# A change to a kernel

A Trainium2 kernel in raw Bass. Each change is traced through the code before it is run; then its result is given, and at the end why.

## The inputs

From the reference program:

~~~python
kernel_name = 'mk_early_fusion_embed_d1_tok_img768_r4_804004'
~~~

The reference program's inputs, by name, type and shape:

~~~text
x: float32 [64, 3, 64, 64]
x_txt: int32 [64, 77]
mask_BS_i1_0: int32 [64, 77]
pos_BS: int32 [64, 77]
mask_BS_i0_1: int32 [64, 77]
itok_BS_0_3: int32 [64, 77]
itok_BS_0_9: int32 [64, 77]
L0_tok_W: float32 [192, 768]
L0_tok_b: float32 [192]
L0_txt_W_word: float32 [30522, 192]
L0_txt_W_type: float32 [2, 192]
L0_txt_W_pos: float32 [128, 192]
L0_txt_W_match_ent: float32 [2, 192]
L0_txt_W_sf_ent: float32 [4, 192]
L0_txt_W_match_tok: float32 [2, 192]
L0_txt_W_sf_tok: float32 [4, 192]
L0_txt_W_etype: float32 [10, 192]
L0_txt_W_atype_ent: float32 [2, 192]
L0_txt_W_amatch: float32 [4, 192]
L0_txt_ln_gamma: float32 [192]
L0_txt_ln_beta: float32 [192]
L0_attn_w_qkv: float32 [192, 768]
L0_attn_temp: float32 [12, 1]
L0_attn_w_out: float32 [768, 192]
L0_attn_b_out: float32 [192]
L0_ffn_P: float32 [8, 192, 16]
L0_ffn_C: float32 [8, 64, 16]
L0_ffn_W1: float32 [8, 64, 16, 32]
L0_ffn_b1: float32 [8, 64, 32]
L0_ffn_W2: float32 [8, 64, 32, 16]
L0_ffn_b2: float32 [8, 64, 16]
L0_ffn_G1: float32 [128, 64]
L0_ffn_g1b: float32 [64]
L0_ffn_G2: float32 [64, 192]
L0_ffn_g2b: float32 [192]
~~~

## The kernel

This version passes the check below. Parts that the changes do not touch are left out, as marked.

~~~python
from contextlib import ExitStack
import numpy as np
import concourse.bass as bass
from concourse import mybir
from concourse.alu_op_type import AluOpType as ALU
ACT = mybir.ActivationFunctionType
AX = mybir.AxisListType
F32 = mybir.dt.float32
BF16 = mybir.dt.bfloat16
I32 = mybir.dt.int32
B = 64
NI, NT = 16, 77
N = NI + NT
TOK = B * N
D = 192
D1 = D - 128
KIN = 768
KC = KIN // 128
JJ = 11
TT = 112
SMALL = 26
HEADS, DH = 12, 64
INNER = HEADS * DH
CH = INNER // 128
UB = 4
UT = UB * N
ST = 124
SUB = UT // ST
UNITS = B // UB
S, R, M, H, G = 8, 16, 64, 32, 64
E = S * M
TN = 496
TILES = TOK // TN
TSUB = TN // ST
EB, KH = M // 16, H // 8
PAIRS = S // 2
BLOCKS = 2 * EB
QUADS = BLOCKS * PAIRS
ZP = [0, 0, 0, 1, 1, 2]
WP = [0, 1, 2, 0, 1, 0]
ZROWS = 6 * R + 3
SENTINEL = -3.0e38
ARENA = 38000
CHOSEN = 3.0e38
EPS_TXT, EPS_LN = 1e-12, 1e-5
OUT1_AT, OUT2_AT = 8, (11, 13)
def wait(eng, sem, value):
    if isinstance(value, int) and value <= 0:
        return
    eng.wait_ge(sem, value)
def build(nc, t):
    with ExitStack() as ctx:
        def sem(name):
            return ctx.enter_context(nc.semaphore(name))
        def sb(name, shape, dt=F32):
            return ctx.enter_context(nc.sbuf_tensor(name, shape, dt))
        h0 = nc.dram_tensor("h0_scratch", (TOK, D), F32, kind="Internal").ap()
        h1d = nc.dram_tensor("h1_scratch", (TOK, D), F32, kind="Internal").ap()
        zq = nc.dram_tensor("z_parts", (3, S * R, TOK), BF16, kind="Internal").ap()
        bq = nc.dram_tensor("bias_codes", (S * R, TOK), F32, kind="Internal").ap()
        gq = nc.dram_tensor("gate_parts", (3, E, TOK), BF16, kind="Internal").ap()
# ... lines 62 to 64 left out
        b2p = sb("b2_pad", [128, PAIRS, 3, 32], BF16)
# ... lines 66 to 69 left out
        arena = sb("arena", [128, ARENA])
        class Carver:
            def __init__(self):
                self.at = 0
# ... lines 74 to 86 left out
        banks = [ctx.enter_context(nc.psum_tensor(f"bank{i}", [128, 512], F32)) for i in range(2)]
        pair0 = ctx.enter_context(nc.psum_tensor("pair0", [128, 2, 512], F32))
        pair1 = ctx.enter_context(nc.psum_tensor("pair1", [128, 2, 512], F32))
        banks += [ctx.enter_context(nc.psum_tensor(f"bank{i}", [128, 512], F32)) for i in range(6, 8)]
# ... lines 91 to 128 left out
        c2 = Carver()
        wq0, wq1 = c2(128, [INNER]), c2(D1, [INNER])
        wout = c2(128, [CH, D])
        bout = c2(1, [D])
        ones2 = c2(1, [ST])
        tempc = c2(128, [1])
        maskh = c2(128, [CH, HEADS])
        headsel = c2(128, [UB, CH, 128])
        pz0, pz1 = c2(128, [128]), c2(D1, [128])
        cbd = c2(128, [E])
        mh2 = c2(ST, [SUB])
        x0 = c2(ST, [SUB, D])
        xr = c2(ST, [SUB, D])
        st = {k: c2(ST, [SUB, 6]) for k in "AG"}
        mv = {k: c2(ST, [SUB, 2]) for k in "AG"}
        ve = {k: c2(ST, [SUB]) for k in "AG"}
        rs = {k: c2(ST, [SUB]) for k in "AG"}
        xn = {k: c2(ST, [SUB, D]) for k in "AG"}
# ... lines 147 to 149 left out
        wsq = c2(128, [CH, UT])
        wpi = c2(128, [CH, UT])
        w2pi = c2(128, [CH, UT])
        n2 = c2(128, [CH, UB])
# ... lines 154 to 158 left out
        pe_ = c2(128, [N])
        psm = c2(128, [1])
        prc = c2(128, [1])
        pi = c2(128, [N + 1])
        pss = c2(128, [1])
        pse = c2(128, [1])
        rsc = c2(128, [CH, UB])
        dots = c2(128, [CH, UB])
        dsc = c2(128, [CH, UB])
        dmi = c2(128, [CH, UB])
        natt = c2(128, [CH, UB])
        h1 = c2(ST, [SUB, D])
# ... lines 171 to 184 left out
        gh = c2(128, [3, 4, UT], BF16)
        bt = c2(128, [UT])
# ... lines 187 to 212 left out
        s_w2l = sem("attention_weights_loaded")
        s_c2 = sem("attention_constants")
        s_c2d = sem("attention_constants_dve")
        s_x0, s_xr = sem("x0_loaded"), sem("residual_loaded")
        s_st = {k: sem(f"stats_{k}") for k in "AG"}
        s_mv = {k: sem(f"moments_{k}") for k in "AG"}
        s_ve = {k: sem(f"var_eps_{k}") for k in "AG"}
        s_rs = {k: sem(f"rstd_{k}") for k in "AG"}
        s_xn = {k: sem(f"normed_{k}") for k in "AG"}
        s_tp = {k: sem(f"transposed_{k}") for k in "AG"}
        s_xt_ = {k: sem(f"xT_copied_{k}") for k in "AG"}
        s_wp = sem("w_product")
        s_wv, s_wsq = sem("w_copied"), sem("w_squared")
        s_n2, s_nm, s_inv, s_L = sem("norms_summed"), sem("norms_floored"), sem("norms_inverted"), sem("head_weights")
        s_lg, s_lt, s_lm, s_pe = sem("logits"), sem("logits_tempered"), sem("logits_max"), sem("logits_exp")
        s_pr, s_pi, s_ps, s_pse, s_pix = (sem("pi_recip"), sem("pi_made"), sem("pi_sum"), sem("pi_sum_eps"),
                                          sem("pi_complete"))
        s_pb = sem("pi_spread")
        s_wpi, s_rsc = sem("w_pi"), sem("pi_scale_copied")
        s_w2pi = sem("w2_pi")
        s_dt, s_ds, s_dm, s_na = sem("dots_summed"), sem("dots_scaled"), sem("dots_negated"), sem("neg_attn")
        s_o, s_hp, s_h1, s_h1d = sem("attended"), sem("out_product"), sem("h1_ready"), sem("h1_stored")
# ... lines 235 to 238 left out
        s_sd, s_se, s_gu, s_gs, s_gr, s_gg = (sem("scores_shifted"), sem("scores_exp"), sem("gates_raw"),
                                              sem("gates_summed"), sem("gates_recip"), sem("gates_ready"))
        s_gt, s_g1, s_grr, s_g2, s_g3, s_gd = (sem("gates_transposed"), sem("gate_part1"), sem("gate_rest"),
                                               sem("gate_part2"), sem("gate_part3"), sem("gates_stored"))
# ... lines 243 to 250 left out
        def wait_apart(eng, *waits):
            held = [(sm, v if isinstance(v, int) else eng.to_reg(v)) for sm, v in waits]
            if any(not isinstance(v, int) for _, v in held):
                eng.wait_ge(s_const, 1)
            for sm, v in held:
                wait(eng, sm, v)
        gate_banks, code_bank, out_bank = banks[0:2], banks[3], banks[2]
        def gt_bank(s):
            return (banks[0], banks[1], pair1[:, 1])[s]
        def chunk(s, block, k):
            return (s * EB + block) * KH + k
# ... lines 262 to 271 left out
        s_bp, s_bt, s_bd, s_bl = (sem("bias_product"), sem("bias_copied"), sem("bias_stored"),
                                  sem("bias_loaded"))
        s_cb = sem("bias_added")
        def stage1_over(eng):
            wait(eng, s_todma[0], 64 * 6)
            wait(eng, s_todma[1], 64 * 5)
            wait(eng, s_idma[0], 16 * 4)
            wait(eng, s_idma[1], 16 * 4)
            wait(eng, s_stack, 16 * 9)
            wait(eng, s_split, 5)
            wait(eng, s_b2s, 10)
        def has(u):
            return not isinstance(u, int) or 0 <= u < UNITS
        def stage2_over(eng):
            wait(eng, s_h1d, 16 * UNITS)
            wait(eng, s_zd, 48 * UNITS)
            wait(eng, s_gd, 48 * UNITS)
            wait(eng, s_bd, 16 * UNITS)
        block = ctx.enter_context(nc.Block())
        @block.sync
        def _(sp):
# ... lines 293 to 327 left out
            stage1_over(sp)
            sp.dma_start(wq0, t["w_qkv"][0:128]).then_inc(s_w2l, 16)
            sp.dma_start(wq1, t["w_qkv"][128:D]).then_inc(s_w2l, 16)
            sp.dma_start(wout, t["w_out"].rearrange("(c p) e -> p c e", p=128)).then_inc(s_w2l, 16)
            sp.dma_start(bout, t["b_out"]).then_inc(s_w2l, 16)
            sp.dma_start(pz0, t["pz"][0:128]).then_inc(s_w2l, 16)
            sp.dma_start(pz1, t["pz"][128:D]).then_inc(s_w2l, 16)
            wait_apart(sp, (s_c2d, 1))
            for b in range(UB):
                sp.dma_start(tempc[32 * b:32 * b + HEADS], t["temp"]).then_inc(s_w2l, 16)
            for s in range(S):
                sp.dma_start(cbd[R * s:R * s + R, M * s:M * s + M], t["ct"][R * s:R * s + R]).then_inc(s_w2l, 16)
            def load_x0(u):
                wait_apart(sp, (s_xn["A"], u))
                sp.dma_start(x0, h0_u[u]).then_inc(s_x0, 16)
            def load_xr(u):
                wait_apart(sp, (s_h1, u))
                sp.dma_start(xr, h0_u[u]).then_inc(s_xr, 16)
            def store_h1(u):
                wait_apart(sp, (s_h1, u + 1))
                sp.dma_start(h1_u[u], h1).then_inc(s_h1d, 16)
            def store_codes(u):
                wait_apart(sp, (s_z3, u + 1))
                for p in range(3):
                    sp.dma_start(zq[p, :, bass.ds(u * UT, UT)], zh[:, p]).then_inc(s_zd, 16)
            def store_gates(u):
                wait_apart(sp, (s_g3, SUB * (u + 1)))
# ... lines 355 to 435 left out
        def _(pool):
# ... lines 437 to 514 left out
            for part in range(3):
                for o in range(2):
# ... lines 517 to 520 left out
                    if part < 2:
                        p_.tensor_tensor(b2r[rows], src[rows], b2p[rows, :, part, 16 * o:16 * o + 16],
                                         ALU.subtract).then_inc(s_b2s, 1)
                        done += 1
                        pool.wait_ge(s_b2s, done)
                src = b2r
            stage1_over(pool)
            p_.memset(maskh, 0.0)
            p_.memset(headsel, 0.0)
            p_.memset(ones2, 1.0)
            p_.memset(lsel, 0.0)
            p_.memset(mh2, -0.5).then_inc(s_c2, 1)
            for o in range(2):
# ... lines 534 to 543 left out
            def rstd(k, u, eps):
                wait_apart(pool, (s_mv[k], u + 1), (s_xn[k], u))
                p_.tensor_scalar_add(ve[k], mv[k][:, :, 1], eps).then_inc(s_ve[k], 1)
                wait(pool, s_ve[k], u + 1)
                p_.tensor_tensor(rs[k], ve[k], mh2, ALU.pow).then_inc(s_rs[k], 1)
            def z_rest(u):
                wait(pool, s_z1, u + 1)
                p_.tensor_tensor(zr, zf, zh[:, 0], ALU.subtract).then_inc(s_zr, 1)
            def z_part3(u):
                wait(pool, s_z2, u + 1)
                p_.tensor_tensor(zh[:, 2], zr, zh[:, 1], ALU.subtract).then_inc(s_z3, 1)
            def shift(u, s):
                wait(pool, s_v8, SUB * u + s + 1)
                wait(pool, s_se, SUB * u)
                p_.tensor_tensor(sd[:, s].rearrange("p (a b) -> p a b", a=S), sc[:, s, :, 0:M],
                                 v8[:, s, :, 0:1].to_broadcast([ST, S, M]), ALU.subtract).then_inc(s_sd, 1)
            def gates(u, s):
                wait(pool, s_gr, SUB * u + s + 1)
                wait(pool, s_gt, SUB * u)
                p_.tensor_tensor(gg[:, s].rearrange("p (a b) -> p a b", a=S),
                                 gu[:, s].rearrange("p (a b) -> p a b", a=S),
                                 gr[:, s].unsqueeze(2).to_broadcast([ST, S, M]), ALU.mult).then_inc(s_gg, 1)
            def gate_part3(u, s):
                wait(pool, s_g2, SUB * u + s + 1)
                p_.tensor_tensor(gh[:, 2, :, ST * s:ST * s + ST], grr[:, s],
                                 gh[:, 1, :, ST * s:ST * s + ST], ALU.subtract).then_inc(s_g3, 1)
            def w2_pi(u):
                for c in range(CH):
                    wait(pool, s_wpi, CH * u + c + 1)
                    p_.tensor_tensor(w2pi[:, c], wpi[:, c], wv[:, c], ALU.mult).then_inc(s_w2pi, 1)
            def attended(u):
                wait(pool, s_na, u + 1)
                wait(pool, s_w2pi, CH * (u + 1))
                for c in range(CH):
                    o = wpi[:, c].rearrange("p (b n) -> p b n", b=UB)
                    p_.tensor_tensor(o, o, natt[:, c].unsqueeze(2).to_broadcast([128, UB, N]),
                                     ALU.mult).then_inc(s_o, 1)
            def pass_pool(i):
                a, b, g = i, i - 1, i - 2
                if has(a):
                    rstd("A", a, EPS_LN)
                if has(g):
                    rstd("G", g, EPS_LN)
                if has(b):
                    w2_pi(b)
                if has(g):
                    z_rest(g)
                    shift(g, 0)
                if has(b):
                    attended(b)
                if has(g):
                    shift(g, 1)
                    z_part3(g)
                    gates(g, 0)
                    shift(g, 2)
                    gates(g, 1)
                    gate_part3(g, 0)
                    gates(g, 2)
                    gate_part3(g, 1)
                    gate_part3(g, 2)
            for i in range(4):
                pass_pool(i)
            with pool.Fori(4, UNITS) as i:
                pass_pool(i)
            for i in range(UNITS, UNITS + 2):
                pass_pool(i)
            stage2_over(pool)
            p_.memset(zst[96:ZROWS], 1.0).then_inc(s_ones, 1)
            pool.wait_ge(s_ones, 1)
            p_.memset(y1[G:G + 1], 1.0).then_inc(s_ones, 1)
            with pool.Fori(0, TILES) as tile:
                wait_apart(pool, (s_comb, tile + 1), (s_bl, 16 * (tile + 1)))
                p_.tensor_tensor(code, comb, bias_t, ALU.add).then_inc(s_cb, 1)
        @block.scalar
        def _(act):
# ... lines 619 to 626 left out
            def xT(k, u):
                wait(act, s_tp[k], u + 1)
                a_.copy(xt0[k], banks[0][:, 0:UT])
                a_.copy(xt1[k], banks[1][0:D1, 0:UT]).then_inc(s_xt_[k], 1)
            def w_copy(u, c):
                wait(act, s_wp, CH * u + c + 1)
                wait(act, s_w2pi, CH * (u - 1) + c + 1)
                src = pair0[:, c % 2, 0:UT]
                a_.copy(wv[:, c], src).then_inc(s_wv, 1)
                a_.activation(wsq[:, c], src, ACT.Square).then_inc(s_wsq, 1)
            def copy_bias(u):
                wait(act, s_bp, u + 1)
                wait(act, s_bd, 16 * u)
                a_.copy(bt, pair1[:, 1, 0:UT]).then_inc(s_bt, 1)
            def z_copies(u):
                wait(act, s_z, u + 1)
                wait(act, s_zd, 48 * u)
                wait(act, s_z3, u)
                a_.copy(zf, pair1[:, 1, 0:UT]).then_inc(s_zf, 1)
                a_.copy(zh[:, 0], pair1[:, 1, 0:UT]).then_inc(s_z1, 1)
            def z_part2(u):
                wait(act, s_zr, u + 1)
                a_.copy(zh[:, 1], zr).then_inc(s_z2, 1)
            def scores_copy(u, s):
                wait(act, s_sp, SUB * u + s + 1)
# ... lines 652 to 654 left out
            def logits_exp(u):
                wait(act, s_lm, u + 1)
                a_.activation(pe_, lg, ACT.Exp, bias=nmax, accum_out=psm).then_inc(s_pe, 1)
            def scores_exp(u, s):
                wait(act, s_sd, SUB * u + s + 1)
                wait(act, s_gu, SUB * u)
                a_.activation(se[:, s], sd[:, s], ACT.Exp).then_inc(s_se, 1)
            def gate_part1(u, s):
                wait(act, s_gt, SUB * u + s + 1)
                if s == 0:
                    wait(act, s_gd, 48 * u)
                    wait(act, s_bp, u)
                a_.copy(gh[:, 0, :, ST * s:ST * s + ST],
                        gt_bank(s)[:, 0:4 * ST].rearrange("p (a b) -> p a b", a=4)).then_inc(s_g1, 1)
            def gate_part2(u, s):
                wait(act, s_grr, SUB * u + s + 1)
                a_.copy(gh[:, 1, :, ST * s:ST * s + ST], grr[:, s]).then_inc(s_g2, 1)
            def pass_act(i):
                a, g = i, i - 2
                if has(a):
                    xT("A", a)
                if has(g):
                    xT("G", g)
                if has(g - 1):
                    copy_bias(g - 1)
                if has(g):
                    z_copies(g)
                for c in range(CH):
                    if has(a):
                        w_copy(a, c)
                    if has(g):
                        if c < SUB:
                            scores_copy(g, c)
                        if c == 1:
                            z_part2(g)
                        if c == 3:
                            scores_exp(g, 0)
                if has(g):
                    scores_exp(g, 1)
                    gate_part1(g, 0)
                if has(a):
                    logits_exp(a)
                if has(g):
                    scores_exp(g, 2)
                    gate_part2(g, 0)
                    for s in range(1, SUB):
                        gate_part1(g, s)
                        gate_part2(g, s)
# ... lines 703 to 740 left out
        def _(dve):
# ... lines 742 to 799 left out
            dve.wait_ge(s_c2, 7)
            dve.wait_ge(s_c2d, 2)
            dve.wait_ge(s_w2l, 16 * (6 + UB + S))
            def stats(k, u, src):
                for s in range(SUB):
                    last = v_.bn_stats(st[k][:, s], src[:, s])
                last.then_inc(s_st[k], 1)
                wait_apart(dve, (s_st[k], u + 1))
                for s in range(SUB):
                    last = v_.bn_aggr(mv[k][:, s], st[k][:, s])
                last.then_inc(s_mv[k], 1)
            def norm(k, u, src):
                wait(dve, s_rs[k], u + 1)
                wait(dve, s_tp[k], u)
                for s in range(SUB):
                    last = v_.tensor_scalar(xn[k][:, s], src[:, s], mv[k][:, s, 0:1], rs[k][:, s:s + 1],
                                            ALU.subtract, ALU.mult)
                last.then_inc(s_xn[k], 1)
            def top(u, s):
                n = SUB * u + s
                wait_apart(dve, (s_sc, n + 1), (s_sd, n - s))
                for g in range(S):
                    last = v_.max(v8[:, s, g], sc[:, s, g, 0:M])
                last.then_inc(s_v8, 1)
                wait(dve, s_v8, n + 1)
                v_.tensor_copy(v4[:, s, :, 0:4], v8[:, s, :, 0:4]).then_inc(s_v4, 1)
                wait_apart(dve, (s_v4, n + 1))
                for g in range(S):
                    last = v_.match_replace(mr[:, s, g], v4[:, s, g], sc[:, s, g], CHOSEN)
                last.then_inc(s_mr, 1)
            def raw(u, s):
                n = SUB * u + s
                wait(dve, s_se, n + 1)
                wait(dve, s_mr, n + 1)
                wait(dve, s_gg, n - s)
                v_.scalar_tensor_tensor(out=gu[:, s].rearrange("p (a b) -> p a b", a=S), in0=mr[:, s, :, 0:M],
                                        scalar=CHOSEN, in1=se[:, s].rearrange("p (a b) -> p a b", a=S),
                                        op0=ALU.is_equal, op1=ALU.mult).then_inc(s_gu, 1)
                wait(dve, s_gu, n + 1)
                v_.tensor_reduce(gs[:, s], gu[:, s].rearrange("p (a b) -> p a b", a=S), AX.X, ALU.add).then_inc(s_gs, 1)
                wait(dve, s_gs, n + 1)
                v_.reciprocal(gr[:, s], gs[:, s]).then_inc(s_gr, 1)
            def rest(u, s):
                n = SUB * u + s
                wait(dve, s_g1, n + 1)
                wait(dve, s_g3, SUB * u)
                v_.tensor_tensor(grr[:, s], gt_bank(s)[:, 0:4 * ST].rearrange("p (a b) -> p a b", a=4),
                                 gh[:, 0, :, ST * s:ST * s + ST], ALU.subtract).then_inc(s_grr, 1)
            def make_pi(u):
                wait(dve, s_pe, u + 1)
                v_.reciprocal(prc, psm).then_inc(s_pr, 1)
                wait(dve, s_pr, u + 1)
                v_.tensor_scalar(pi[:, 0:N], pe_, prc, None, ALU.mult).then_inc(s_pi, 1)
                wait(dve, s_pi, u + 1)
                v_.tensor_reduce(pss, pi[:, 0:N], AX.X, ALU.add).then_inc(s_ps, 1)
                wait(dve, s_ps, u + 1)
                v_.tensor_scalar(pse, pss, 1e-8, None, ALU.add).then_inc(s_pse, 1)
                wait(dve, s_pse, u + 1)
                v_.reciprocal(pi[:, N:N + 1], pse).then_inc(s_pix, 1)
            def w_pi(u, c):
                wait(dve, s_pb, CH * u + c + 1)
                pb = pair0[:, c % 2, 0:UB * (N + 1)].rearrange("p (b n) -> p b n", b=UB)
                v_.tensor_tensor(wpi[:, c].rearrange("p (b n) -> p b n", b=UB),
                                 wv[:, c].rearrange("p (b n) -> p b n", b=UB), pb[:, :, 0:N],
                                 ALU.mult).then_inc(s_wpi, 1)
                v_.tensor_copy(rsc[:, c], pb[:, :, N]).then_inc(s_rsc, 1)
            def attn_dots(u):
                for c in range(CH):
                    wait(dve, s_w2pi, CH * u + c + 1)
                    v_.tensor_reduce(dots[:, c], w2pi[:, c].rearrange("p (b n) -> p b n", b=UB), AX.X,
                                     ALU.add).then_inc(s_dt, 1)
                wait(dve, s_dt, CH * (u + 1))
                wait(dve, s_rsc, CH * (u + 1))
                v_.tensor_tensor(dsc, dots, rsc, ALU.mult).then_inc(s_ds, 1)
                wait(dve, s_ds, u + 1)
                v_.tensor_scalar(dmi, dsc, -1.0, -1.0, ALU.mult, ALU.add).then_inc(s_dm, 1)
                wait(dve, s_dm, u + 1)
                v_.reciprocal(natt, dmi).then_inc(s_na, 1)
            def norms(u, c):
                wait(dve, s_wsq, CH * u + c + 1)
                v_.tensor_reduce(n2[:, c], wsq[:, c].rearrange("p (b n) -> p b n", b=UB), AX.X,
                                 ALU.add).then_inc(s_n2, 1)
            def head_weights(u):
                wait(dve, s_n2, CH * (u + 1))
                v_.tensor_scalar(n2m, n2, 1e-24, None, ALU.max).then_inc(s_nm, 1)
                wait(dve, s_nm, u + 1)
                v_.reciprocal(inv, n2m).then_inc(s_inv, 1)
                wait(dve, s_inv, u + 1)
                for b in range(UB):
                    last = v_.tensor_tensor(lsel[:, b, :, 0:HEADS], maskh,
                                            inv[:, :, b:b + 1].to_broadcast([128, CH, HEADS]), ALU.mult)
                last.then_inc(s_L, 1)
            def logits_max(u):
                wait(dve, s_lg, u + 1)
                v_.tensor_scalar(lg, pair1[:, 0, 0:N], tempc, None, ALU.mult).then_inc(s_lt, 1)
                wait(dve, s_lt, u + 1)
                v_.tensor_reduce(nmax, lg, AX.X, ALU.max, negate=True).then_inc(s_lm, 1)
            def residual(u):
                wait(dve, s_hp, u + 1)
                wait(dve, s_xr, 16 * (u + 1))
                wait(dve, s_h1d, 16 * u)
                v_.tensor_tensor(h1[:, 0:2], banks[3][0:ST, 0:2 * D].rearrange("p (a b) -> p a b", a=2),
                                 xr[:, 0:2], ALU.add)
                v_.tensor_tensor(h1[:, 2], banks[2][0:ST, 0:D], xr[:, 2], ALU.add).then_inc(s_h1, 1)
            def pass_dve(i):
                a, b, g = i, i - 1, i - 2
                if has(a):
                    wait(dve, s_x0, 16 * (a + 1))
                    stats("A", a, x0)
                if has(b):
                    make_pi(b)
                if has(g):
                    wait(dve, s_h1, g + 1)
                    stats("G", g, h1)
                if has(a):
                    norm("A", a, x0)
                if has(b):
                    w_pi(b, 0)
                    w_pi(b, 1)
                if has(g):
                    norm("G", g, h1)
                if has(b):
                    for c in range(2, CH):
                        w_pi(b, c)
                    attn_dots(b)
                if has(g):
                    top(g, 0)
                if has(a):
                    norms(a, 0)
                    norms(a, 1)
                if has(g):
                    top(g, 1)
                if has(a):
                    norms(a, 2)
                    norms(a, 3)
                if has(g):
                    raw(g, 0)
                if has(a):
                    norms(a, 4)
                    norms(a, 5)
                    head_weights(a)
                if has(g):
                    top(g, 2)
                if has(a):
                    logits_max(a)
                if has(g):
                    rest(g, 0)
                    raw(g, 1)
                    raw(g, 2)
                    rest(g, 1)
                    rest(g, 2)
                if has(b):
                    residual(b)
            for i in range(4):
                pass_dve(i)
            with dve.Fori(4, UNITS) as i:
                pass_dve(i)
            for i in range(UNITS, UNITS + 2):
                pass_dve(i)
            stage2_over(dve)
            def gate_quad(tile, quad):
                wait(dve, s_hid, 2 * QUADS * tile + 2 * quad + 2)
                wait(dve, s_gb, QUADS * tile + quad + 1)
                block, j = divmod(quad, PAIRS)
                if j == 0:
                    wait(dve, s_code, QUADS * tile + PAIRS * (block - 1))
                v_.tensor_tensor(gated[:, block % 2, j], hid[:, quad % 4],
                                 gate_banks[quad % 2][:, 0:TN].unsqueeze(1).to_broadcast([128, KH, TN]),
                                 ALU.mult).then_inc(s_gat, 1)
            def add_out(tile, half, par):
                wait(dve, s_f2, 2 * tile + half + 1)
# ... lines 971 to 994 left out
        def _(pe):
# ... lines 996 to 1022 left out
            def transposes(k, u, other_done):
                wait(pe, s_xn[k], u + 1)
                wait(pe, *other_done)
                for s in range(SUB):
                    t_.transpose(banks[0][:, ST * s:ST * s + ST], xn[k][:, s, 0:128], ident[0:ST, 0:ST])
                    last = t_.transpose(banks[1][0:D1, ST * s:ST * s + ST], xn[k][:, s, 128:D],
                                        ident[0:ST, 0:ST])
                last.then_inc(s_tp[k], 1)
            def w_product(u, c):
                if c == 0:
                    wait(pe, s_xt_["A"], u + 1)
                if c < 2:
                    wait(pe, s_rsc, CH * (u - 1) + 5 + c)
                else:
                    wait(pe, s_wsq, CH * u + c - 1)
                o = pair0[:, c % 2, 0:UT]
                t_.matmul(o, wq0[:, 128 * c:128 * c + 128], xt0["A"], start=True, stop=False)
                t_.matmul(o, wq1[:, 128 * c:128 * c + 128], xt1["A"], start=False, stop=True).then_inc(s_wp, 1)
            def bias(u):
                wait(pe, s_g3, SUB * (u + 1))
                for i in range(6):
                    for j in range(PAIRS):
                        mm = t_.matmul(pair1[32 * j:32 * j + 32, 1, 0:UT], b2p[:, j, WP[i]], gh[:, ZP[i], j],
                                       start=(i == 0), stop=(i == 5), skip_group_check=True)
                mm.then_inc(s_bp, 1)
            def z_product(u):
                wait(pe, s_xt_["G"], u + 1)
                wait(pe, s_bt, u)
                t_.matmul(pair1[:, 1, 0:UT], pz0, xt0["G"], start=True, stop=False)
                t_.matmul(pair1[:, 1, 0:UT], pz1, xt1["G"], start=False, stop=True).then_inc(s_z, 1)
            def scores(u, s):
                if s == 0:
                    wait(pe, s_zf, u + 1)
                    wait(pe, s_h1, u + 1)
                wait(pe, s_sc, SUB * u + s)
                t_.matmul(banks[2][0:ST, :], zf[:, ST * s:ST * s + ST], cbd, start=True, stop=True).then_inc(s_sp, 1)
            def logits(u):
                wait(pe, s_L, u + 1)
                for b in range(UB):
                    for c in range(CH):
                        last = t_.matmul(pair1[32 * b:32 * b + 32, 0, 0:N], lsel[:, b, c],
                                         wsq[:, c, N * b:N * b + N], start=(c == 0), stop=(c == CH - 1))
                last.then_inc(s_lg, 1)
            def spread_pi(u, c):
                wait(pe, s_pix, u + 1)
                if c < 2:
                    wait(pe, s_wsq, CH * u + 5 + c)
                else:
                    wait(pe, s_rsc, CH * u + c - 1)
                for b in range(UB):
                    last = t_.matmul(pair0[:, c % 2, (N + 1) * b:(N + 1) * (b + 1)], headsel[:, b, c],
                                     pi, start=True, stop=True)
                last.then_inc(s_pb, 1)
            def gates_transposed(u, s):
                wait(pe, s_z1, u + 1)
                wait(pe, s_gg, SUB * u + s + 1)
                for q in range(4):
                    last = t_.transpose(gt_bank(s)[:, ST * q:ST * q + ST], gg[:, s, 128 * q:128 * q + 128],
                                        ident[0:ST, 0:ST])
                last.then_inc(s_gt, 1)
            def out_product(u, s):
                if s == 0:
                    wait(pe, s_o, CH * (u + 1))
                    wait(pe, s_h1, u)
                if s == 2:
                    wait(pe, s_sc, SUB * u)
                o = banks[3][0:ST, D * s:D * s + D] if s < 2 else banks[2][0:ST, 0:D]
                for c in range(CH):
                    t_.matmul(o, wpi[:, c, ST * s:ST * s + ST], wout[:, c], start=(c == 0), stop=False)
                last = t_.matmul(o, ones2, bout, start=False, stop=True)
                if s == 2:
                    last.then_inc(s_hp, 1)
            def pass_pe(i):
                a, b, g = i, i - 1, i - 2
                gates_read = (s_grr, SUB * (g - 1) + 2)
                if has(b):
                    spread_pi(b, 0)
                    spread_pi(b, 1)
                if has(a):
                    transposes("A", a, gates_read)
                if has(b):
                    spread_pi(b, 2)
                    spread_pi(b, 3)
                if has(g):
                    transposes("G", g, (s_xt_["A"], a + 1) if has(a) else gates_read)
                if has(g - 1):
                    bias(g - 1)
                if has(b):
                    spread_pi(b, 4)
                    spread_pi(b, 5)
                if has(g):
                    z_product(g)
                for c in range(CH):
                    if has(a):
                        w_product(a, c)
                    if has(g) and c < SUB:
                        scores(g, c)
                if has(g):
                    gates_transposed(g, 0)
                if has(a):
                    logits(a)
                for s in range(SUB):
                    if has(b):
                        out_product(b, s)
                    if has(g) and s < SUB - 1:
                        gates_transposed(g, s + 1)
            for i in range(4):
                pass_pe(i)
            with pe.Fori(4, UNITS) as i:
# ... lines 1132 to 1217 left out
def kernel(**inputs):
# ... lines 1219 to 1221 left out
    def ids(x):
        return x.reshape(4, 16, 11, 7).transpose(2, 0, 1, 3)
# ... lines 1224 to 1259 left out
    for name, v in arrays.items():
        v = np.ascontiguousarray(v)
        feed["in_" + name] = v
        t[name] = nc.dram_tensor("in_" + name, v.shape, mybir.dt.from_np(v.dtype), kind="ExternalInput").ap()
    t["out"] = nc.dram_tensor("out_h", (B, N, D), F32, kind="ExternalOutput").ap()
# ... lines 1265 to 1268 left out
~~~

## The check

Each version is built for the chip and then run in the instruction-level simulator with its race detector on. The run must end, and the outputs must be finite and agree with the reference within bounds. A version can fail by a data race, a semaphore race, a deadlock, NaN or inf, wrong values, a read of memory that it has not written, or a refusal by the build. The simulator fills memory that was never written with NaN and refuses most reads of bytes that still belong to an earlier tile. The race detector takes semaphore waits and drains, with what follows from them, as order. Queue order serves between TensorE's matmuls and transposes, except in the row-tile case below; on another engine it does not order a compute instruction's write after an earlier compute instruction's read, whatever the distance. It also counts as data races, when nothing orders them, two engines on one PSUM bank and 32-partition quadrant, reads included; two matmuls from different row tiles of one tiling mode into one bank and quadrant; and two Pool instructions in which different Q7 cores both read or both write the same 16 partitions, the cores being counted from each operand's start partition. A wait on an engine's compute instruction covers its earlier compute instructions. Most reads of SBUF or PSUM bytes last written under another tensor's name are refused, padding included.

## Change 1, to the kernel above

~~~diff
--- before.py
+++ after.py
@@ -129,8 +129,7 @@
         c2 = Carver()
         wq0, wq1 = c2(128, [INNER]), c2(D1, [INNER])
         wout = c2(128, [CH, D])
-        bout = c2(1, [D])
-        ones2 = c2(1, [ST])
+        bout = c2(ST, [D])
         tempc = c2(128, [1])
         maskh = c2(128, [CH, HEADS])
         headsel = c2(128, [UB, CH, 128])
@@ -139,6 +138,7 @@
         mh2 = c2(ST, [SUB])
         x0 = c2(ST, [SUB, D])
         xr = c2(ST, [SUB, D])
+        xb = c2(ST, [SUB, D])
         st = {k: c2(ST, [SUB, 6]) for k in "AG"}
         mv = {k: c2(ST, [SUB, 2]) for k in "AG"}
         ve = {k: c2(ST, [SUB]) for k in "AG"}
@@ -213,7 +213,7 @@
         s_w2l = sem("attention_weights_loaded")
         s_c2 = sem("attention_constants")
         s_c2d = sem("attention_constants_dve")
-        s_x0, s_xr = sem("x0_loaded"), sem("residual_loaded")
+        s_x0, s_xr, s_xb = sem("x0_loaded"), sem("residual_loaded"), sem("residual_biased")
         s_st = {k: sem(f"stats_{k}") for k in "AG"}
         s_mv = {k: sem(f"moments_{k}") for k in "AG"}
         s_ve = {k: sem(f"var_eps_{k}") for k in "AG"}
@@ -223,7 +223,7 @@
         s_xt_ = {k: sem(f"xT_copied_{k}") for k in "AG"}
         s_wp = sem("w_product")
         s_wv, s_wsq = sem("w_copied"), sem("w_squared")
-        s_n2, s_nm, s_inv, s_L = sem("norms_summed"), sem("norms_floored"), sem("norms_inverted"), sem("head_weights")
+        s_nm, s_inv, s_L = sem("norms_floored"), sem("norms_inverted"), sem("head_weights")
         s_lg, s_lt, s_lm, s_pe = sem("logits"), sem("logits_tempered"), sem("logits_max"), sem("logits_exp")
         s_pr, s_pi, s_ps, s_pse, s_pix = (sem("pi_recip"), sem("pi_made"), sem("pi_sum"), sem("pi_sum_eps"),
                                           sem("pi_complete"))
@@ -329,7 +329,7 @@
             sp.dma_start(wq0, t["w_qkv"][0:128]).then_inc(s_w2l, 16)
             sp.dma_start(wq1, t["w_qkv"][128:D]).then_inc(s_w2l, 16)
             sp.dma_start(wout, t["w_out"].rearrange("(c p) e -> p c e", p=128)).then_inc(s_w2l, 16)
-            sp.dma_start(bout, t["b_out"]).then_inc(s_w2l, 16)
+            sp.dma_start(bout, t["b_out"][0:1, :].to_broadcast([ST, D])).then_inc(s_w2l, 16)
             sp.dma_start(pz0, t["pz"][0:128]).then_inc(s_w2l, 16)
             sp.dma_start(pz1, t["pz"][128:D]).then_inc(s_w2l, 16)
             wait_apart(sp, (s_c2d, 1))
@@ -341,7 +341,7 @@
                 wait_apart(sp, (s_xn["A"], u))
                 sp.dma_start(x0, h0_u[u]).then_inc(s_x0, 16)
             def load_xr(u):
-                wait_apart(sp, (s_h1, u))
+                wait_apart(sp, (s_xb, u))
                 sp.dma_start(xr, h0_u[u]).then_inc(s_xr, 16)
             def store_h1(u):
                 wait_apart(sp, (s_h1, u + 1))
@@ -527,7 +527,6 @@
             stage1_over(pool)
             p_.memset(maskh, 0.0)
             p_.memset(headsel, 0.0)
-            p_.memset(ones2, 1.0)
             p_.memset(lsel, 0.0)
             p_.memset(mh2, -0.5).then_inc(s_c2, 1)
             for o in range(2):
@@ -571,41 +570,54 @@
                 for c in range(CH):
                     wait(pool, s_wpi, CH * u + c + 1)
                     p_.tensor_tensor(w2pi[:, c], wpi[:, c], wv[:, c], ALU.mult).then_inc(s_w2pi, 1)
-            def attended(u):
-                wait(pool, s_na, u + 1)
-                wait(pool, s_w2pi, CH * (u + 1))
-                for c in range(CH):
-                    o = wpi[:, c].rearrange("p (b n) -> p b n", b=UB)
-                    p_.tensor_tensor(o, o, natt[:, c].unsqueeze(2).to_broadcast([128, UB, N]),
-                                     ALU.mult).then_inc(s_o, 1)
+            def attended(u, c):
+                if c == 0:
+                    wait(pool, s_na, u + 1)
+                    wait(pool, s_w2pi, CH * (u + 1))
+                o = wpi[:, c].rearrange("p (b n) -> p b n", b=UB)
+                p_.tensor_tensor(o, o, natt[:, c].unsqueeze(2).to_broadcast([128, UB, N]), ALU.mult).then_inc(s_o, 1)
+            def residual_biased(u):
+                wait(pool, s_xr, 16 * (u + 1))
+                wait(pool, s_h1, u)
+                p_.tensor_tensor(xb, xr, bout.unsqueeze(1).to_broadcast([ST, SUB, D]), ALU.add).then_inc(s_xb, 1)
             def pass_pool(i):
                 a, b, g = i, i - 1, i - 2
-                if has(a):
-                    rstd("A", a, EPS_LN)
                 if has(g):
                     rstd("G", g, EPS_LN)
                 if has(b):
                     w2_pi(b)
                 if has(g):
                     z_rest(g)
-                    shift(g, 0)
-                if has(b):
-                    attended(b)
-                if has(g):
-                    shift(g, 1)
+                for c in range(CH):
+                    if has(b):
+                        attended(b, c)
+                    if has(g):
+                        if c == 0:
+                            shift(g, 0)
+                        if c == 3:
+                            shift(g, 1)
+                if has(g):
                     z_part3(g)
                     gates(g, 0)
                     shift(g, 2)
+                if has(b):
+                    residual_biased(b)
+                if has(g):
                     gates(g, 1)
                     gate_part3(g, 0)
+                if has(a + 1):
+                    rstd("A", a + 1, EPS_LN)
+                if has(g):
                     gates(g, 2)
                     gate_part3(g, 1)
                     gate_part3(g, 2)
+            pool.wait_ge(s_w2l, 16 * (6 + UB + S))
+            rstd("A", 0, EPS_LN)
             for i in range(4):
                 pass_pool(i)
-            with pool.Fori(4, UNITS) as i:
+            with pool.Fori(4, UNITS - 1) as i:
                 pass_pool(i)
-            for i in range(UNITS, UNITS + 2):
+            for i in range(UNITS - 1, UNITS + 2):
                 pass_pool(i)
             stage2_over(pool)
             p_.memset(zst[96:ZROWS], 1.0).then_inc(s_ones, 1)
@@ -633,11 +645,14 @@
                 wait(act, s_w2pi, CH * (u - 1) + c + 1)
                 src = pair0[:, c % 2, 0:UT]
                 a_.copy(wv[:, c], src).then_inc(s_wv, 1)
-                a_.activation(wsq[:, c], src, ACT.Square).then_inc(s_wsq, 1)
+                for b in range(UB):
+                    last = a_.activation(wsq[:, c, N * b:N * b + N], src[:, N * b:N * b + N], ACT.Square,
+                                         accum_out=n2[:, c, b:b + 1])
+                last.then_inc(s_wsq, 1)
             def copy_bias(u):
                 wait(act, s_bp, u + 1)
                 wait(act, s_bd, 16 * u)
-                a_.copy(bt, pair1[:, 1, 0:UT]).then_inc(s_bt, 1)
+                a_.copy(bt, pair1[:, 0, 0:UT]).then_inc(s_bt, 1)
             def z_copies(u):
                 wait(act, s_z, u + 1)
                 wait(act, s_zd, 48 * u)
@@ -671,12 +686,12 @@
                 a_.copy(gh[:, 1, :, ST * s:ST * s + ST], grr[:, s]).then_inc(s_g2, 1)
             def pass_act(i):
                 a, g = i, i - 2
+                if has(g - 1):
+                    copy_bias(g - 1)
                 if has(a):
                     xT("A", a)
                 if has(g):
                     xT("G", g)
-                if has(g - 1):
-                    copy_bias(g - 1)
                 if has(g):
                     z_copies(g)
                 for c in range(CH):
@@ -800,21 +815,23 @@
             dve.wait_ge(s_c2, 7)
             dve.wait_ge(s_c2d, 2)
             dve.wait_ge(s_w2l, 16 * (6 + UB + S))
-            def stats(k, u, src):
+            def bn_stats(k, u, src):
                 for s in range(SUB):
                     last = v_.bn_stats(st[k][:, s], src[:, s])
                 last.then_inc(s_st[k], 1)
+            def bn_aggr(k, u):
                 wait_apart(dve, (s_st[k], u + 1))
                 for s in range(SUB):
                     last = v_.bn_aggr(mv[k][:, s], st[k][:, s])
                 last.then_inc(s_mv[k], 1)
-            def norm(k, u, src):
-                wait(dve, s_rs[k], u + 1)
-                wait(dve, s_tp[k], u)
-                for s in range(SUB):
-                    last = v_.tensor_scalar(xn[k][:, s], src[:, s], mv[k][:, s, 0:1], rs[k][:, s:s + 1],
-                                            ALU.subtract, ALU.mult)
-                last.then_inc(s_xn[k], 1)
+            def norm(k, u, src, s):
+                if s == 0:
+                    wait(dve, s_rs[k], u + 1)
+                    wait(dve, s_tp[k], u)
+                one = v_.tensor_scalar(xn[k][:, s], src[:, s], mv[k][:, s, 0:1], rs[k][:, s:s + 1],
+                                       ALU.subtract, ALU.mult)
+                if s == SUB - 1:
+                    one.then_inc(s_xn[k], 1)
             def top(u, s):
                 n = SUB * u + s
                 wait_apart(dve, (s_sc, n + 1), (s_sd, n - s))
@@ -831,7 +848,7 @@
                 n = SUB * u + s
                 wait(dve, s_se, n + 1)
                 wait(dve, s_mr, n + 1)
-                wait(dve, s_gg, n - s)
+                wait(dve, s_gg, SUB * u)
                 v_.scalar_tensor_tensor(out=gu[:, s].rearrange("p (a b) -> p a b", a=S), in0=mr[:, s, :, 0:M],
                                         scalar=CHOSEN, in1=se[:, s].rearrange("p (a b) -> p a b", a=S),
                                         op0=ALU.is_equal, op1=ALU.mult).then_inc(s_gu, 1)
@@ -845,17 +862,33 @@
                 wait(dve, s_g3, SUB * u)
                 v_.tensor_tensor(grr[:, s], gt_bank(s)[:, 0:4 * ST].rearrange("p (a b) -> p a b", a=4),
                                  gh[:, 0, :, ST * s:ST * s + ST], ALU.subtract).then_inc(s_grr, 1)
-            def make_pi(u):
-                wait(dve, s_pe, u + 1)
-                v_.reciprocal(prc, psm).then_inc(s_pr, 1)
-                wait(dve, s_pr, u + 1)
-                v_.tensor_scalar(pi[:, 0:N], pe_, prc, None, ALU.mult).then_inc(s_pi, 1)
-                wait(dve, s_pi, u + 1)
-                v_.tensor_reduce(pss, pi[:, 0:N], AX.X, ALU.add).then_inc(s_ps, 1)
-                wait(dve, s_ps, u + 1)
-                v_.tensor_scalar(pse, pss, 1e-8, None, ALU.add).then_inc(s_pse, 1)
-                wait(dve, s_pse, u + 1)
-                v_.reciprocal(pi[:, N:N + 1], pse).then_inc(s_pix, 1)
+            def start_pass(i):
+                a, u, g = i, i - 1, i - 2
+                if has(u):
+                    wait(dve, s_pe, u + 1)
+                    v_.reciprocal(prc, psm).then_inc(s_pr, 1)
+                if has(g):
+                    bn_stats("G", g, h1)
+                if has(u):
+                    wait(dve, s_pr, u + 1)
+                    v_.tensor_scalar(pi[:, 0:N], pe_, prc, None, ALU.mult).then_inc(s_pi, 1)
+                if has(g):
+                    bn_aggr("G", g)
+                if has(a):
+                    norm("A", a, x0, 0)
+                if has(u):
+                    wait(dve, s_pi, u + 1)
+                    v_.tensor_reduce(pss, pi[:, 0:N], AX.X, ALU.add).then_inc(s_ps, 1)
+                if has(a):
+                    norm("A", a, x0, 1)
+                if has(u):
+                    wait(dve, s_ps, u + 1)
+                    v_.tensor_scalar(pse, pss, 1e-8, None, ALU.add).then_inc(s_pse, 1)
+                if has(a):
+                    norm("A", a, x0, 2)
+                if has(u):
+                    wait(dve, s_pse, u + 1)
+                    v_.reciprocal(pi[:, N:N + 1], pse).then_inc(s_pix, 1)
             def w_pi(u, c):
                 wait(dve, s_pb, CH * u + c + 1)
                 pb = pair0[:, c % 2, 0:UB * (N + 1)].rearrange("p (b n) -> p b n", b=UB)
@@ -863,11 +896,11 @@
                                  wv[:, c].rearrange("p (b n) -> p b n", b=UB), pb[:, :, 0:N],
                                  ALU.mult).then_inc(s_wpi, 1)
                 v_.tensor_copy(rsc[:, c], pb[:, :, N]).then_inc(s_rsc, 1)
-            def attn_dots(u):
-                for c in range(CH):
-                    wait(dve, s_w2pi, CH * u + c + 1)
-                    v_.tensor_reduce(dots[:, c], w2pi[:, c].rearrange("p (b n) -> p b n", b=UB), AX.X,
-                                     ALU.add).then_inc(s_dt, 1)
+            def attn_dots(u, c):
+                wait(dve, s_w2pi, CH * u + c + 1)
+                v_.tensor_reduce(dots[:, c], w2pi[:, c].rearrange("p (b n) -> p b n", b=UB), AX.X,
+                                 ALU.add).then_inc(s_dt, 1)
+            def neg_attn(u):
                 wait(dve, s_dt, CH * (u + 1))
                 wait(dve, s_rsc, CH * (u + 1))
                 v_.tensor_tensor(dsc, dots, rsc, ALU.mult).then_inc(s_ds, 1)
@@ -875,12 +908,8 @@
                 v_.tensor_scalar(dmi, dsc, -1.0, -1.0, ALU.mult, ALU.add).then_inc(s_dm, 1)
                 wait(dve, s_dm, u + 1)
                 v_.reciprocal(natt, dmi).then_inc(s_na, 1)
-            def norms(u, c):
-                wait(dve, s_wsq, CH * u + c + 1)
-                v_.tensor_reduce(n2[:, c], wsq[:, c].rearrange("p (b n) -> p b n", b=UB), AX.X,
-                                 ALU.add).then_inc(s_n2, 1)
             def head_weights(u):
-                wait(dve, s_n2, CH * (u + 1))
+                wait(dve, s_wsq, CH * (u + 1))
                 v_.tensor_scalar(n2m, n2, 1e-24, None, ALU.max).then_inc(s_nm, 1)
                 wait(dve, s_nm, u + 1)
                 v_.reciprocal(inv, n2m).then_inc(s_inv, 1)
@@ -896,65 +925,60 @@
                 v_.tensor_reduce(nmax, lg, AX.X, ALU.max, negate=True).then_inc(s_lm, 1)
             def residual(u):
                 wait(dve, s_hp, u + 1)
-                wait(dve, s_xr, 16 * (u + 1))
+                wait(dve, s_xb, u + 1)
                 wait(dve, s_h1d, 16 * u)
                 v_.tensor_tensor(h1[:, 0:2], banks[3][0:ST, 0:2 * D].rearrange("p (a b) -> p a b", a=2),
-                                 xr[:, 0:2], ALU.add)
-                v_.tensor_tensor(h1[:, 2], banks[2][0:ST, 0:D], xr[:, 2], ALU.add).then_inc(s_h1, 1)
+                                 xb[:, 0:2], ALU.add)
+                v_.tensor_tensor(h1[:, 2], banks[2][0:ST, 0:D], xb[:, 2], ALU.add).then_inc(s_h1, 1)
+            def stats_a(u):
+                wait(dve, s_x0, 16 * (u + 1))
+                bn_stats("A", u, x0)
+                bn_aggr("A", u)
             def pass_dve(i):
                 a, b, g = i, i - 1, i - 2
-                if has(a):
-                    wait(dve, s_x0, 16 * (a + 1))
-                    stats("A", a, x0)
-                if has(b):
-                    make_pi(b)
-                if has(g):
-                    wait(dve, s_h1, g + 1)
-                    stats("G", g, h1)
-                if has(a):
-                    norm("A", a, x0)
+                start_pass(i)
                 if has(b):
                     w_pi(b, 0)
                     w_pi(b, 1)
                 if has(g):
-                    norm("G", g, h1)
+                    for s in range(SUB):
+                        norm("G", g, h1, s)
                 if has(b):
+                    w_pi(b, 2)
+                    w_pi(b, 3)
+                    attn_dots(b, 0)
+                    attn_dots(b, 1)
+                    w_pi(b, 4)
+                    w_pi(b, 5)
                     for c in range(2, CH):
-                        w_pi(b, c)
-                    attn_dots(b)
+                        attn_dots(b, c)
+                    neg_attn(b)
                 if has(g):
                     top(g, 0)
+                    top(g, 1)
+                    raw(g, 0)
+                    top(g, 2)
+                    raw(g, 1)
                 if has(a):
-                    norms(a, 0)
-                    norms(a, 1)
-                if has(g):
-                    top(g, 1)
-                if has(a):
-                    norms(a, 2)
-                    norms(a, 3)
-                if has(g):
-                    raw(g, 0)
-                if has(a):
-                    norms(a, 4)
-                    norms(a, 5)
                     head_weights(a)
                 if has(g):
-                    top(g, 2)
+                    raw(g, 2)
+                    rest(g, 0)
+                if has(a + 1):
+                    stats_a(a + 1)
                 if has(a):
                     logits_max(a)
                 if has(g):
-                    rest(g, 0)
-                    raw(g, 1)
-                    raw(g, 2)
                     rest(g, 1)
                     rest(g, 2)
                 if has(b):
                     residual(b)
+            stats_a(0)
             for i in range(4):
                 pass_dve(i)
-            with dve.Fori(4, UNITS) as i:
+            with dve.Fori(4, UNITS - 1) as i:
                 pass_dve(i)
-            for i in range(UNITS, UNITS + 2):
+            for i in range(UNITS - 1, UNITS + 2):
                 pass_dve(i)
             stage2_over(dve)
             def gate_quad(tile, quad):
@@ -1040,14 +1064,15 @@
                 t_.matmul(o, wq1[:, 128 * c:128 * c + 128], xt1["A"], start=False, stop=True).then_inc(s_wp, 1)
             def bias(u):
                 wait(pe, s_g3, SUB * (u + 1))
+                wait(pe, s_lt, u + 3 if has(u + 2) else UNITS)
                 for i in range(6):
                     for j in range(PAIRS):
-                        mm = t_.matmul(pair1[32 * j:32 * j + 32, 1, 0:UT], b2p[:, j, WP[i]], gh[:, ZP[i], j],
+                        mm = t_.matmul(pair1[32 * j:32 * j + 32, 0, 0:UT], b2p[:, j, WP[i]], gh[:, ZP[i], j],
                                        start=(i == 0), stop=(i == 5), skip_group_check=True)
                 mm.then_inc(s_bp, 1)
             def z_product(u):
                 wait(pe, s_xt_["G"], u + 1)
-                wait(pe, s_bt, u)
+                wait(pe, s_grr, SUB * u)
                 t_.matmul(pair1[:, 1, 0:UT], pz0, xt0["G"], start=True, stop=False)
                 t_.matmul(pair1[:, 1, 0:UT], pz1, xt1["G"], start=False, stop=True).then_inc(s_z, 1)
             def scores(u, s):
@@ -1058,6 +1083,7 @@
                 t_.matmul(banks[2][0:ST, :], zf[:, ST * s:ST * s + ST], cbd, start=True, stop=True).then_inc(s_sp, 1)
             def logits(u):
                 wait(pe, s_L, u + 1)
+                wait(pe, s_bt, u - 2)
                 for b in range(UB):
                     for c in range(CH):
                         last = t_.matmul(pair1[32 * b:32 * b + 32, 0, 0:N], lsel[:, b, c],
@@ -1088,25 +1114,21 @@
                     wait(pe, s_sc, SUB * u)
                 o = banks[3][0:ST, D * s:D * s + D] if s < 2 else banks[2][0:ST, 0:D]
                 for c in range(CH):
-                    t_.matmul(o, wpi[:, c, ST * s:ST * s + ST], wout[:, c], start=(c == 0), stop=False)
-                last = t_.matmul(o, ones2, bout, start=False, stop=True)
+                    last = t_.matmul(o, wpi[:, c, ST * s:ST * s + ST], wout[:, c], start=(c == 0), stop=(c == CH - 1))
                 if s == 2:
                     last.then_inc(s_hp, 1)
             def pass_pe(i):
                 a, b, g = i, i - 1, i - 2
                 gates_read = (s_grr, SUB * (g - 1) + 2)
-                if has(b):
-                    spread_pi(b, 0)
-                    spread_pi(b, 1)
+                if has(g - 1):
+                    bias(g - 1)
                 if has(a):
                     transposes("A", a, gates_read)
                 if has(b):
-                    spread_pi(b, 2)
-                    spread_pi(b, 3)
+                    for c in range(4):
+                        spread_pi(b, c)
                 if has(g):
                     transposes("G", g, (s_xt_["A"], a + 1) if has(a) else gates_read)
-                if has(g - 1):
-                    bias(g - 1)
                 if has(b):
                     spread_pi(b, 4)
                     spread_pi(b, 5)
@@ -1117,15 +1139,20 @@
                         w_product(a, c)
                     if has(g) and c < SUB:
                         scores(g, c)
+                if has(b):
+                    out_product(b, 0)
                 if has(g):
                     gates_transposed(g, 0)
+                if has(b):
+                    out_product(b, 1)
                 if has(a):
                     logits(a)
-                for s in range(SUB):
-                    if has(b):
-                        out_product(b, s)
-                    if has(g) and s < SUB - 1:
-                        gates_transposed(g, s + 1)
+                if has(g):
+                    gates_transposed(g, 1)
+                if has(b):
+                    out_product(b, 2)
+                if has(g):
+                    gates_transposed(g, 2)
             for i in range(4):
                 pass_pe(i)
             with pe.Fori(4, UNITS) as i:
~~~

### Trace

1. The hunks in order.
 - c2 carver: `bout` grows to `[ST, D]`, `ones2` goes, `xb` `[ST, SUB, D]` is added.
 - Semaphores: `s_xb` added, `s_n2` gone.
 - SP: `bout` is loaded by broadcast; `load_xr` waits on `s_xb`.
 - Pool: `attended` goes per c, `residual_biased` is new, `rstd("A")` moves one unit ahead, and pass UNITS-1 is peeled.
 - ACT: `wsq` in four parts with `accum_out` into `n2`; `copy_bias` reads `pair1[:, 0]` and goes first in its pass.
 - DVE: `stats` is split, `start_pass` is new, `norms` is gone, `residual` reads `xb`, and the pass is reordered.
 - PE: `bias` moves to `pair1[:, 0]` with an `s_lt` wait; `z_product` waits on `s_grr`; `logits` waits on `s_bt`; `out_product` loses the bias matmul and is interleaved.

2. Space: `bout` at width D existed before. The growth is `xb`, 3*192*4 = 2304 bytes per partition, less `ones2` at 124*4 = 496 bytes, so 1808 bytes in a fixed arena. The total cannot be formed from the printed lines.

3. Who writes `bout` and `xb` before they are read? `bout` is one of six DMAs on `s_w2l`. Pool now does `pool.wait_ge(s_w2l, 16 * (6 + UB + S))`, the full 16*18 = 288, before its first pass. `xb` comes from `residual_biased(u)` after `s_xr` 16(u+1). DVE reads it after `s_xb` u+1. Overwriting `xb` waits for `s_h1` u, whose last increment follows the earlier reads. `load_xr(u)` waits for `s_xb` u, so the previous read of `xr` has ended. All closed.

4. Can ACT overwrite `n2` while `head_weights` still reads it? `w_copy(u, c)` waits on `s_w2pi` CH*(u-1)+c+1. That Pool instruction waited on `s_wpi` from `w_pi(u-1, c)`, which DVE issues after `head_weights(u-1)`. A wait covers the earlier DVE instructions, so this closes. The forward direction has `wait(dve, s_wsq, CH * (u + 1))`.

5. Bank `pair1[:, 0]` is now shared by `logits` and `bias`. In pass i, `bias(i-3)` waits for `s_lt` >= i, which is `logits_max(i-1)` having read the bank. `logits(i)` waits for `s_bt` >= i-2, which is `copy_bias(i-3)`. At i=3 the values are 3 and 1. In the tail the `s_lt` value becomes UNITS. The sharing is ordered in both directions.

6. Bank `pair1[:, 1]`: `z_product(g)` waits for `s_grr` SUB*g, so `rest(g-1, 2)` has read the transposed gates. `rest` itself waited on `s_g1`, so ACT's read is over too. For g=0 the value is 0 and no reader exists yet. Closed.

7. `start_pass` drops `wait(dve, s_h1, g + 1)` before the statistics of `h1`. Does anything else order `residual(g)` before `bn_stats("G", g, h1)`? In pass 2 DVE waits for `s_pe` >= 2, which comes from `logits_exp(1)` on ACT. That depends on `logits_max(1)`, issued before `residual(0)`, so the wait says nothing about `h1`. The printed order is `residual(0)`, a `reciprocal` into `prc`, then `bn_stats`. The Trainium skill's VectorE page warns that the drain does not make a same-engine read-after-write safe, but also says that one intervening DVE op removed the stale read it measured. Here one op lies between. No semaphore closes this, so a possible data race remains on the list.

8. Is the new DVE order compatible with the unchanged ACT order? Take pass 2: a=2, b=1, g=0. DVE issues `top(0,0)`, `top(0,1)`, `raw(0,0)`, `top(0,2)`, `raw(0,1)`, `head_weights(2)`, `raw(0,2)`, `rest(0,0)`, `stats_a(3)`, and only then `logits_max(2)`.
 `raw(0,2)` has n=2 and begins with `wait(dve, s_se, n + 1)`, so `s_se` must reach 3. Only `scores_exp` increments `s_se`, once per call, so the third is `scores_exp(0,2)`.

9. ACT in pass 2. The diff changes only the head of `pass_act`; its printed tail stands. That tail issues `scores_exp(0,1)`, `gate_part1(0,0)`, then `logits_exp(2)`, then `scores_exp(0,2)`.
 `logits_exp(2)` begins with `wait(act, s_lm, u + 1)`, so `s_lm` must reach 3. Only `logits_max` increments it, and passes 0 and 1 leave it at 2. The third increment belongs to `logits_max(2)`.

10. Put together: DVE holds at `raw(0,2)` with `s_se` at 2, waiting for an ACT instruction that stands behind `logits_exp(2)`. ACT holds at `logits_exp(2)` with `s_lm` at 2, waiting for a DVE instruction that stands behind `raw(0,2)`. The Trainium skill's PSUM page states that the ScalarE and VectorE queues are strict FIFO, so neither engine can step round its wait.
 Can another engine supply the missing counts? No: both semaphores have a single producer function in the code.
 The old DVE order put `logits_max(a)` before `raw(g, 1)` and `raw(g, 2)`, so `s_lm` reached 3 without `scores_exp(0,2)`. The new order closes the cycle.

11. Is pass 2 actually reached? In passes 0 and 1 `has(g)` is false, so no `raw` call is made and `logits_max` is free to run. `stats_a(0)` runs before the loop, and Pool's `rstd("A", 0)` supplies the first `s_rs`. `stats_a(1)` in pass 0 precedes `rstd("A", 1)`. In pass 1 `out_product(0, s)` waits for `s_o` 6 from `attended(0, c)`, whose `s_na` comes from `neg_attn(0)`. Nothing there is circular, so execution comes to pass 2.

12. Does something else stall pass 2 earlier? Pool's `gates(0,0)` needs `s_gr` 1 from `raw(0,0)`, which needs `scores_exp(0,0)`, issued on ACT at c == 3. `shift(0,2)` follows `gates(0,0)` on Pool. `head_weights(2)` needs `s_wsq` 18, posted by ACT inside the c loop. All are available. After that DVE and ACT stop as in step 10, and Pool's `gates(0,2)` and the later PE work stop behind them.

13. Remaining places, briefly. `scores_copy`, the tails of `pass_sp` and the tile phase are left out and not judged. The final `bias` and `copy_bias` of unit UNITS-1 lie in lines left out. `out_product` now ends its group with `stop=(c == CH - 1)`, and the increment stays on the last matmul at s == 2.

14. Ranking. The cycle between `raw(0,2)` and `logits_exp(2)` is certain on every schedule, from fixed queue order and exact counts. The unwaited `h1` read in step 7 is earlier in the program, but is a finding only if the detector counts this same-engine read across an intervening instruction. The forecast is that the run stops in pass 2 with DVE and ACT waiting on each other, with a reported data race on `h1` as the less likely first failure.

Verdict before the run: it deadlocks (chance of passing: 3 in 100).

### Result

The version failed with a data race.

~~~text
RaceCondition: Single-core race (core 0)
READ(arena) without proper synchronization with prior op WRITE(arena) which is DVE instruction #240, but this READ is only synchronized with DVE instructions through #239.
Prior Instruction I-3246 : DVE TensorTensor wait:S[residual_biased]>=1 out=[dt.float32@arena_set+21397:[[38000, 124], [1, 384]]] in=[dt.float32@bank7_set:[[512, 124], [1, 384]], dt.float32@arena_set+7948:[[38000, 124], [1, 384]]] op=AluOpType.add 
Current Instruction I-3250 : DVE BNStats out=[dt.float32@arena_set+8542:[[38000, 124], [1, 6]]] in=[dt.float32@arena_set+21397:[[38000, 124], [1, 192]]] 
~~~

## Trying a fix

Step 7 found it: DVE write #240 is `residual(0)` filling `h1[:, 0:2]`; the BNStats in `start_pass` lacks `wait(dve, s_h1, g + 1)`, so restore that. Step 10's cycle stands behind it; `raw(g, 2)` must follow `logits_max(a)` to break it.

~~~diff
--- before.py
+++ after.py
@@ -869,4 +869,5 @@
                     v_.reciprocal(prc, psm).then_inc(s_pr, 1)
                 if has(g):
+                    wait(dve, s_h1, g + 1)
                     bn_stats("G", g, h1)
                 if has(u):
@@ -963,5 +964,4 @@
                     head_weights(a)
                 if has(g):
-                    raw(g, 2)
                     rest(g, 0)
                 if has(a + 1):
@@ -970,4 +970,5 @@
                     logits_max(a)
                 if has(g):
+                    raw(g, 2)
                     rest(g, 1)
                     rest(g, 2)
~~~

`s_h1` reaches g + 1 in the previous DVE pass, so the wait orders both residual writes and cannot stall. `logits_max(a)` now runs before `raw(g, 2)`; `rest(g, 0)` needs only `gate_part1(g, 0)`, which ACT issues before `logits_exp(a)`. No buffer or count changes. The remaining risk is the left-out order of SP: from pass 2 on, `stats_a(a + 1)` needs its x0 load before the gates of unit g are complete. A pass is likelier than not. Chance of passing: 72 in 100.

The patched version passed the check.

The run shows that the hunks together pass. The added wait cures the race by restoring the order that the change dropped; that the move of `raw(g, 2)` is needed was recounted, not run alone. "`raw(g, 2)` must follow `logits_max(a)`" is too strong: ACT issuing `scores_exp(g, 2)` before `logits_exp(a)` would break the cycle too. "`rest(g, 0)` needs only `gate_part1(g, 0)`" passes over its `wait(dve, s_g3, SUB * u)`, which asks for the third gate parts of the units before g, made by Pool in earlier passes. The patch gives up issuing `raw(g, 2)` before `logits_max(a)`. It was not run on a chip.

## Why change 1 failed

The check's rule decides: outside TensorE, order comes from semaphore waits and drains. Before the change, `wait(dve, s_h1, g + 1)` protected this read. For the second fault, two in-order queues deadlock when each waits for an instruction behind the other's wait.

For the chip the race is unclear: the VectorE page's clean result with one intervening op is a measurement, not a guarantee; two ops lie here.

The trace in hindsight. Step 7 found the pair and the removed wait, yet left it as "a possible data race"; step 14 made it a finding "only if the detector counts this same-engine read across an intervening instruction". That was treated as open although the check settles it. Step 7 had already shown that the `s_pe` wait does not reach `residual(0)`, so the race was certain, and it stands at the start of pass 2, before `raw(0,2)`. Step 12 searched only for earlier stalls, not for an earlier failure. Step 7's one op is counted from the end of `residual(0)`; between the reported pair there are two, the `h1[:, 2]` add and the `reciprocal` into `prc`. Step 3's "one of six DMAs on `s_w2l`" counts only the first group; its 288 is right for all eighteen.

The cycle of steps 8 to 10 recounts correctly, but no run showed it: the race came first, and the patched version no longer has the cycle.

To carry over. When a reordering drops a wait before a VectorE read of data that VectorE wrote, find a remaining semaphore path or drain that covers the write, through the write or a later VectorE instruction; if none does, this check reports a race even with other instructions between. Rank faults by where execution meets them first.
